# A change to a kernel

A Trainium2 kernel in raw Bass. Each change is traced through the code before it is run; then its result is given, and at the end why.

## The inputs

From the reference program:

~~~python
kernel_name = 'mk_prb_d4_jaxref_r8_c8f0d7'
~~~

The reference program's inputs, by name, type and shape:

~~~text
L0_attn_hidden_states: float32 [4, 1024, 256]
L0_attn_w_qkv: float32 [768, 256]
L0_attn_b_qkv: float32 [768]
L0_ffn_Wsh_up: float32 [2, 256, 128]
L0_ffn_Wsh_down: float32 [2, 128, 256]
L0_ffn_Wrt_up: float32 [16, 256, 128]
L0_ffn_Wrt_down: float32 [16, 128, 256]
L0_ffn_W_router: float32 [256, 16]
L1_attn_wq: float32 [256, 256]
L1_attn_wk: float32 [256, 256]
L1_attn_wv: float32 [256, 256]
L1_attn_wo: float32 [256, 256]
L1_attn_lq1: float32 [32]
L1_attn_lk1: float32 [32]
L1_attn_lq2: float32 [32]
L1_attn_lk2: float32 [32]
L1_ffn_gate_cp: float32 [2033]
L1_ffn_up_cp: float32 [2033]
L1_ffn_down_cp: float32 [2033]
L2_attn_norm1_w: float32 [256]
L2_attn_norm1_b: float32 [256]
L2_attn_norm2_w: float32 [256]
L2_attn_norm2_b: float32 [256]
L2_attn_time_decay: float32 [256]
L2_attn_time_faaaa: float32 [256]
L2_attn_Wr: float32 [256, 256]
L2_attn_Wk: float32 [256, 256]
L2_attn_Wv: float32 [256, 256]
L2_attn_Wo: float32 [256, 256]
L2_attn_time_mix_r: float32 [1, 1, 256]
L2_attn_time_mix_k: float32 [1, 1, 256]
L2_attn_time_mix_v: float32 [1, 1, 256]
L2_attn_Wcr: float32 [256, 256]
L2_attn_Wck: float32 [256, 768]
L2_attn_Wcv: float32 [768, 256]
L2_attn_cm_mix: float32 [1, 1, 256]
L2_ffn_w_gate_up: float32 [2048, 256]
L2_ffn_w_proj: float32 [256, 1024]
L3_attn_w_qkv: float32 [768, 256]
L3_attn_b_qkv: float32 [768]
L3_attn_w_out: float32 [256, 256]
L3_attn_b_out: float32 [256]
L3_ffn_gate_w: float32 [8, 256]
L3_ffn_w_up: float32 [704, 256]
L3_ffn_w_gate: float32 [704, 256]
L3_ffn_w_down: float32 [256, 704]
L3_ffn_up_A: float32 [8, 16, 256]
L3_ffn_up_B: float32 [8, 704, 16]
L3_ffn_gate_A: float32 [8, 16, 256]
L3_ffn_gate_B: float32 [8, 704, 16]
L3_ffn_down_A: float32 [8, 16, 704]
L3_ffn_down_B: float32 [8, 256, 16]
~~~

## The kernel

This version passes the check below. Parts that the changes do not touch are left out, as marked.

~~~python
import concourse.bass as bass
from concourse import mybir
from contextlib import ExitStack, contextmanager
import numpy as np
F32 = mybir.dt.float32
F16 = mybir.dt.float16
BF16 = mybir.dt.bfloat16
F32R = mybir.dt.float32r
U32 = mybir.dt.uint32
ALU = mybir.AluOpType
ACT = mybir.ActivationFunctionType
AX = mybir.AxisListType
RMAX = bass.bass_isa.ReduceOp.max
RADD = bass.bass_isa.ReduceOp.add
B, S, D = 4, 1024, 256
P = 128
H = P // 2
NT = S // P
KD = D // P
CH = 512
NC = S // CH
TC = CH // P
HD = 16
NM = 16
# ... lines 25 to 31 left out
F1 = 1024
# ... lines 33 to 40 left out
NQ = S // QT
# ... lines 42 to 64 left out
def view(ap, *dims):
    if len(dims) == 1:
        return ap
    names = " ".join(f"d{i}" for i in range(len(dims)))
# ... lines 69 to 71 left out
def begin_batch(sp, m, src, batch):
    for chunk_stored in m.stored:
        sp.wait_ge(chunk_stored, 16)
        sp.sem_clear(chunk_stored)
    sp.dma_start(m.acc[:, :, :], tiles_of(src)[:, bass.ds(batch * NT, NT), :]).then_inc(m.acc_in, 16)
    sp.dma_start(m.x[:, :, :], tiles_of(src)[:, bass.ds(batch * NT + NT, NT), :]).then_inc(m.x_in, 16)
# ... lines 78 to 80 left out
def store_sums(sp, m, dst, batch, added):
    for t in range(0, NT, TC):
        sp.wait_ge(added, t + TC)
        sp.dma_start(tiles_of(dst)[:, bass.ds(batch * NT + t, TC), :], m.acc[:, t:t + TC, :]).then_inc(m.stored[t // TC], 16)
# ... lines 85 to 96 left out
def setup_constants(nc, m, f, io):
    with stage(nc, "cleared", "selected", "psum_cleared", "tables_in", pool=True) as \
            (block, cleared, selected, psum_cleared, tables_in):
        @block.gpsimd
        def _(pool):
# ... lines 102 to 120 left out
            def place(out, compare, fill, base, pattern, channel_multiplier=1):
# ... lines 122 to 127 left out
            place(m.mask_col[:, 0, :], ALU.is_ge, NEG, 0, [[-1, P]])
            place(m.mask_col[:, 1, :], ALU.is_ge, NEG, 0, [[-1, P]])
            for j in range(2):
                for base in (0, -H) if j == 0 else (H, 0):
                    place(m.mask_row[:, j, :], ALU.not_equal, 1.0, base, [[-1, P]])
            place(m.mask_row[:, 0, H:P], ALU.is_ge, 0.0, -1, [[0, H]], 0)
            place(m.mask_row[:, 1, 0:H], ALU.is_ge, 0.0, -1, [[0, H]], 0)
            for last in (H - 1, P - 1):
                place(m.mask_row[:, 1, H:P], ALU.not_equal, 0.0, -last, [[0, H]])
                place(m.mask_row[:, 1, 0:H], ALU.not_equal, 1.0, -last, [[0, H]])
                place(m.mask_col[:, 1, :], ALU.not_equal, NEG, -last, [[0, P]])
# ... lines 139 to 149 left out
        def _(sp):
            sp.dma_start(m.x[:, :, :], rows(io.x[0])).then_inc(m.x_in, 16)
            for c in range(NC):
                sp.dma_start(m.sums[4 * B, c * CH:(c + 1) * CH, :], io.x[B, c * CH:(c + 1) * CH, :]).then_inc(m.stored[c], 16)
# ... lines 154 to 159 left out
def load_weights(nc, m, early, early_in, late=(), late_in=None):
    with nc.Block(no_gpsimd_drain=True) as block:
        @block.sync
        def _(sp):
            for i in range(0, len(early), 2):
                sp.dma_start(*early[i]).then_inc(early_in[i] if isinstance(early_in, list) else early_in, 16)
            for dst, src in late:
                sp.dma_start(dst, src).then_inc(late_in, 16)
# ... lines 168 to 171 left out
class Normalisation:
    SEMAPHORES = ("stats", "std_in", "std_done", "rstd_in", "normed", "tile_turned", "pair_stored")
    def __init__(self, m, src, dst, dst_t, sems, scale_w, scale_b, ready=None, place=0):
        self.m, self.src, self.dst, self.dst_t = m, src, dst, dst_t
        self.scale_w, self.scale_b = scale_w, scale_b
        self.ready = ready
# ... lines 178 to 189 stand in the diff
        dve.wait_ge(self.std_in, NT)
        dve.tensor_scalar(self.veps, self.var[:, :, 1], LN_EPS, None, ALU.add).then_inc(self.std_in, 1)
        dve.wait_ge(self.std_done, 1)
        dve.reciprocal(self.rstd, self.std).then_inc(self.rstd_in, 1)
        dve.wait_ge(self.rstd_in, 1)
        for t in range(NT):
            dve.tensor_scalar(self.dst[:, t, :], src[:, t, :], self.var[:, t, 0:1], self.rstd[:, t:t + 1],
                              ALU.subtract, ALU.mult).then_inc(self.normed, 1)
    def tensor(self, pe):
        for t in range(NT):
            pe.wait_ge(self.normed, t + 1)
            for k in range(KD):
                at = (2 * k + t % 2) * P
                last = pe.transpose(self.m.ps[:, self.bank + t // 2, at:at + P], self.dst[:, t, k * P:(k + 1) * P],
# ... lines 204 to 212 stand in the diff
            pair = m.ps[:, self.bank + i, :].rearrange("p (k n) -> p k n", k=KD)
            for k in range(KD):
                last = act.activation(self.dst_t[:, k, cols], pair[:, k, :], ACT.Identity,
                                      bias=self.scale_b[:, k:k + 1], scale=self.scale_w[:, k:k + 1])
            last.then_inc(self.stored, 1)
def norm_places(m, place):
    small = m.norm[:, place, :]
    return (small[:, 0:2 * NT].rearrange("p (t c) -> p t c", c=2), small[:, 2 * NT:8 * NT].rearrange("p (t c) -> p t c", c=6),
            *(small[:, i * NT:(i + 1) * NT] for i in range(8, 11)))
class NextNormalisation:
    SEMAPHORES = ("next_stats", "next_spread", "next_rooted", "next_scaled", "next_normed", "next_turned", "next_kept")
    def __init__(self, m, sems):
        self.m = m
        self.stats, self.spread, self.rooted, self.scaled, self.normed, self.turned, self.kept = sems
        self.var, self.st, self.std, self.rstd, self.veps = norm_places(m, 2)
    def vector_stats(self, dve, t):
        if t == 0:
            dve.wait_ge(self.m.x_in, 16)
        dve.bn_stats(self.st[:, t, :], self.m.x[:, t, :]).then_inc(self.stats, 1)
    def vector_spread(self, dve):
        for t in range(NT):
            dve.wait_ge(self.stats, t + 1)
            dve.bn_aggr(self.var[:, t, :], self.st[:, t, :]).then_inc(self.spread, 1)
        dve.wait_ge(self.spread, NT)
        dve.tensor_scalar(self.veps, self.var[:, :, 1], LN_EPS, None, ALU.add).then_inc(self.spread, 1)
    def scalar_root(self, act):
        act.wait_ge(self.spread, NT + 1)
        act.activation(self.std, self.veps, ACT.Sqrt).then_inc(self.rooted, 1)
    def vector_scale(self, dve):
        dve.wait_ge(self.rooted, 1)
        dve.reciprocal(self.rstd, self.std).then_inc(self.scaled, 1)
    def vector_apply(self, dve, t):
        if t == 0:
            dve.wait_ge(self.scaled, 1)
        dve.tensor_scalar(self.m.xn[:, t, :], self.m.x[:, t, :], self.var[:, t, 0:1], self.rstd[:, t:t + 1],
                          ALU.subtract, ALU.mult).then_inc(self.normed, 1)
    def tensor_turn(self, pe, i, bank):
        pe.wait_ge(self.normed, 2 * (i + 1))
        if i >= 2:
            pe.wait_ge(self.kept, i - 1)
        for k in range(KD):
            for j in range(2):
                last = pe.transpose(self.m.ps[:, bank, (2 * k + j) * P:(2 * k + j + 1) * P],
                                    self.m.xn[:, 2 * i + j, k * P:(k + 1) * P], self.m.ident[:, :])
        last.then_inc(self.turned, 1)
    def vector_keep(self, dve, i, bank):
        dve.wait_ge(self.turned, i + 1)
        dve.tensor_copy(self.m.xn_t[:, :, 2 * i * P:2 * (i + 1) * P],
                        self.m.ps[:, bank, :].rearrange("p (k n) -> p k n", k=KD)).then_inc(self.kept, 1)
    def sync_end(self, sp):
        sp.wait_ge(self.normed, NT)
        sp.sem_clear(self.m.x_in)
def first_normalisation(nc, m):
    with stage(nc, *NextNormalisation.SEMAPHORES) as (block, *sems):
        ahead = NextNormalisation(m, sems)
        @block.vector
        def _(dve):
            for t in range(NT):
                ahead.vector_stats(dve, t)
            ahead.vector_spread(dve)
            ahead.vector_scale(dve)
# ... lines 274 to 287 left out
def attention_operands(nc, m, a, wqkv, bias, table, rms, heads, vd, weights, src, batch, after=None, routed=None,
# ... lines 289 to 302 left out
    names = ["proj", "taken", "steps", "pool_done", "rotated", "hi", "stacked", "turned", "stored", "cleared",
             "rms_in", "rms_std", "squared"]
    router = None if routed is None else PairRouting if w_router.shape[2] == E3 else Routing
    with stage(nc, *names, *(router.SEMAPHORES if routed is not None else ()), pool=True) as \
            (block, proj, taken, steps, pool_done, rotated, hi, stacked, turned, stored,
             cleared, rms_in, rms_std, squared, *route_sems):
        routing = router(m, routed, w_router, route_sems) if routed is not None else None
        @block.sync
        def _(sp):
            if after is not None:
                sp.wait_ge(*after)
            begin_batch(sp, m, src, batch)
# ... lines 315 to 317 left out
        def _(pe):
            def turn(t):
                pe.wait_ge(stacked, 2 * (t + 1))
                if t >= 2:
                    pe.wait_ge(stored, t - 1)
# ... lines 323 to 329 left out
            for t in range(NT):
                if t >= 2:
                    pe.wait_ge(taken, 2 * (t - 1))
                if t == 2 and routing is not None:
                    routing.tensor_logits(pe)
                if t == 4 and routing is not None:
# ... lines 336 to 354 left out
        def _(dve):
            step = Steps(dve, steps)
            def take(t):
# ... lines 358 to 363 left out
                if bias is not None:
# ... lines 365 to 393 left out
            for t in range(NT + lag):
# ... lines 395 to 400 left out
                if routing is not None and 2 <= t < 1 + routing.PARTS:
                    routing.vector(dve, t - 2)
            if routing is not None:
                routing.vector(dve, routing.PARTS - 1, 0)
        @block.scalar
        def _(act):
            def store(t):
                act.wait_ge(turned, t + 1)
                b0 = 4 + 2 * (t % 2)
                act.activation(a.qk_t[:, :, :, t * P:(t + 1) * P].rearrange("p n j c -> p j n c"),
                               m.ps[:, b0:b0 + 2, :].bitcast(F16).rearrange("p j (n c) -> p j n c", c=P),
                               ACT.Copy).then_inc(stored, 1)
# ... lines 413 to 430 left out
            for t in range(NT + lag):
# ... lines 432 to 435 left out
                if t >= lag:
                    store(t - lag)
# ... lines 438 to 443 left out
                if routing is not None and t == routing.EXP_AT:
# ... lines 445 to 498 left out
        before = [i for i in range(n) if self.banks[i] == self.banks[n]]
# ... lines 500 to 507 left out
        _, g, j, qt, c = self.items[n]
# ... lines 509 to 544 left out
        _, g, j, qt, c = self.items[n]
# ... lines 546 to 569 left out
def attention(nc, m, a, maps, width, wout, out_scale, batch, store=None, routed=None):
# ... lines 571 to 580 left out
    spaced = [(step, j, half) for j in range(TC) for step, half in
              [("turn", half) for half in range(halves)] + ([("back", 0), ("project", 0)] if wout is not None else [])]
    finishing = {groups * TC // per_block + lag + 1 + i: place for i, place in enumerate(spaced)}
    in_a_row = [(step, k - d) for k in range(TC + 2) for step, d in (("project", 2), ("turn", 0), ("back", 1))
                if 0 <= k - d < TC and (wout is not None or step == "turn")]
# ... lines 586 to 595 left out
    with stage(nc, "scored", "exped", "masked", "summed", "evac", "turned", "steps", "given", "y_turned", "y_stored",
               "projected", "added", *(NextNormalisation.SEMAPHORES if store is not None else ()),
               pool=routed is not None) as \
            (block, scored, exped, masked, summed, evac, turned, steps, given, y_turned, y_stored, projected, added,
             *next_sems):
        ahead = NextNormalisation(m, next_sems) if store is not None else None
        if routed is not None:
# ... lines 603 to 614 left out
        def _(sp):
            if store is not None:
                sp.sem_clear(m.acc_in)
                ahead.sync_end(sp)
                store_sums(sp, m, store, batch, added)
        @block.tensor
        def _(pe):
# ... lines 622 to 650 left out
            def turn(t, half):
                c, j = divmod(t, TC)
                u = halves * t + half
                if j == 0:
                    pe.wait_ge(evac, groups * (c + 1))
                    if c == 0 and half == 0 and ahead is not None:
                        pe.wait_ge(ahead.kept, NT // 2)
# ... lines 658 to 687 left out
            for block in range(n_blocks + lag):
# ... lines 689 to 697 left out
                if ahead is not None and 0 <= block - NEXT_TURN < NT // 2:
# ... lines 699 to 706 left out
        def _(act):
            for v in range(pairs * n_units):
                n = v // pairs
                q0 = first_query(n)
                if ahead is not None and v == 2 * NEXT_ROOT:
# ... lines 712 to 849 left out
def gated_ffn(nc, m, f, wg, wu, wd, batch, store):
    ni = F1 // P
    units = NC * ni
    with stage(nc, "x_high", "x_low", "upped", "silued", "gated", "high", "low", "downed", "added",
               *NextNormalisation.SEMAPHORES) as \
            (block, x_high, x_low, upped, silued, gated, high, low, downed, added, *next_sems):
        ahead = NextNormalisation(m, next_sems)
# ... lines 857 to 899 left out
        def _(act):
# ... lines 901 to 904 left out
            def split(n):
                c, i = divmod(n, ni)
                act.wait_ge(gated, n + 1)
                act.activation(f.h[:, 0, c % 2, i, :], f.inter[:, n % 3, :], ACT.Copy).then_inc(high, 1)
            split_x(0)
            for n in range(units):
# ... lines 911 to 914 left out
                if n >= 1:
                    split(n - 1)
# ... lines 917 to 920 left out
            split(units - 1)
        @block.vector
        def _(dve):
# ... lines 924 to 929 left out
            def split(n):
                c, i = divmod(n, ni)
                dve.wait_ge(high, n + 1)
                dve.tensor_tensor(f.h[:, 1, c % 2, i, :], f.inter[:, n % 3, :], f.h[:, 0, c % 2, i, :].bitcast(F32),
                                  ALU.subtract).then_inc(low, 1)
# ... lines 935 to 941 left out
            for n in range(units):
# ... lines 943 to 948 left out
                if n >= 1:
                    split(n - 1)
# ... lines 951 to 954 left out
                if 2 <= n < 2 + NT:
                    ahead.vector_stats(dve, n - 2)
                if n == 2 + NT:
                    ahead.vector_spread(dve)
                if n == units - 4:
                    ahead.vector_scale(dve)
# ... lines 961 to 963 left out
            split(units - 1)
# ... lines 965 to 967 left out
class Routing:
# ... lines 969 to 995 left out
    def scalar(self, act):
        act.wait_ge(self.shifted, 1)
        act.activation(self.f.prob[:, :, :], self.f.prob[:, :, :], ACT.Exp).then_inc(self.exped, 1)
    def vector(self, dve, part, bank=None):
# ... lines 1000 to 1033 left out
        if part == 4:
# ... lines 1035 to 1043 left out
            step(dve.scalar_tensor_tensor(f.place[:, :, :], first.unsqueeze(1).broadcast_to([P, NT, E_RT]), float(P),
                                          ranks, ALU.mult, ALU.add))
            for r in range(2):
                dve.tensor_tensor(f.one_hot[:, r, :, :], f.one_hot[:, r, :, :], f.place[:, :, :],
# ... lines 1048 to 1057 left out
def experts(nc, m, f, a, w_all, w_dram, weights):
    pairs = SLOT_TILES // 2
    groups = pairs // 2
    with stage(nc, "upped", "gelued", "downed", "added", "slots_in_0", "slots_in_1", "slots_in_2",
               "slots_in_3", "weights_in_0", "weights_in_1", "weights_in_2", "weights_in_3", "turned", "turn_kept", "tile_upped", "tile_gelued", "tile_downed", "kept",
               *MaximumPass.SEMAPHORES, pool=True) as \
            (block, upped, gelued, downed, added, slots_in_0, slots_in_1, slots_in_2, slots_in_3,
             weights_in_0, weights_in_1, weights_in_2, weights_in_3, turned,
             turn_kept, tile_upped, tile_gelued, tile_downed, kept, *sems):
# ... lines 1067 to 1069 left out
        ahead = 4 * AHEAD
# ... lines 1071 to 1078 left out
        def _(pe):
# ... lines 1080 to 1117 left out
            def tile_down(i, half):
                if half == 0:
                    pe.wait_ge(tile_gelued, i + 1)
                    if i >= 2:
                        pe.wait_ge(kept, i - 1)
# ... lines 1123 to 1154 left out
        def _(act):
# ... lines 1156 to 1162 left out
            for i in range(pairs + 2):
# ... lines 1164 to 1175 left out
                if i >= 2:
# ... lines 1177 to 1181 left out
                    act.activation(f.made[:, g % 2, 2 * (n % 2):2 * (n % 2) + 2, :].rearrange("p i d -> p (i d)"),
                                   m.ps[:, 2 + n % 2, :], ACT.Copy).then_inc(kept, 1)
# ... lines 1184 to 1203 left out
        def _(pool):
            forget(pool, m.combined_in)
            pool.wait_ge(*weights)
            for r in range(2):
                for t in range(NT):
                    pool.indirect_dma_start(m.slots_x[:, :], bass.IndirectOffsetOnAxis(f.slot[:, r, t:t + 1], 0),
                                            m.xn[:, t, :], None).then_inc(m.scattered, 16)
            pool.wait_ge(m.scattered, 16 * 2 * NT)
        @block.sync
        def _(sp):
# ... lines 1214 to 1230 left out
            for i in range(pairs + 2):
# ... lines 1232 to 1239 left out
                if i >= 3 and i % 2 == 1:
                    g = (i - 2) // 2
                    sp.wait_ge(kept, 2 * (g + 1))
                    sp.dma_start(slots_of(m.slots_y, g), f.made[:, g % 2, :, :]).then_inc(m.made_stored[g % 2], 16)
            mp.sync_end(sp)
def spline_weights(nc, m, f, io, wg, wu, wd):
    nt = F1 // P
    ring = f.basis.shape[1]
    with stage(nc, "windows_in", "basis_in_0", "basis_in_1", "basis_in_2", "basis_in_3", "formed", "spread", "steps",
               "turned", "stored", "split", pool=True) as \
            (block, windows_in, basis_in_0, basis_in_1, basis_in_2, basis_in_3, formed, spread, steps, turned, stored,
             split):
# ... lines 1252 to 1256 left out
        for n, (kind, t) in enumerate(tiles):
            if kind == "gu":
                for w, win in ((wg, f.win[:, 0, t, :]), (wu, f.win[:, 1, t, :])):
                    units.append((n, win, [part[:, :, t * P:(t + 1) * P] for part in w]))
            else:
                h, c = divmod(t, 4)
                units.append((n, f.win[:, 2, t, :], [part[:, 2 * c:2 * c + 2, h * P:(h + 1) * P] for part in wd]))
        @block.sync
        def _(sp):
# ... lines 1266 to 1270 left out
            for n, (kind, t) in enumerate(tiles):
                if n >= ring:
                    sp.wait_ge(turned, max(i for i, u in enumerate(units) if u[0] == n - ring) + 1)
                src = basis_gu[t] if kind == "gu" else basis_d[t // 4][t % 4]
                sp.dma_start(f.basis[:, n % ring, :, :], src).then_inc(basis_in[n % ring], 16)
# ... lines 1276 to 1297 left out
        def _(pe):
            for i, (n, win, out) in enumerate(units):
                if i >= 4:
                    pe.wait_ge(stored, 2 * (i - 3))
# ... lines 1302 to 1316 left out
        def _(act):
            for i, (n, win, out) in enumerate(units):
                act.wait_ge(turned, i + 1)
                turned_w = m.ps[:, i % 4, 0:D].rearrange("p (k n) -> p k n", k=KD)
                if i >= 2:
                    act.wait_ge(split, i - 1)
                act.activation(out[0], turned_w, ACT.Copy).then_inc(stored, 1)
                act.activation(f.whole[:, i % 2, :, :], turned_w, ACT.Copy).then_inc(stored, 1)
        @block.gpsimd
        def _(pool):
            for i, (n, win, out) in enumerate(units):
                pool.wait_ge(stored, 2 * (i + 1))
                pool.tensor_tensor(out[1], f.whole[:, i % 2, :, :], out[0].bitcast(F32), ALU.subtract).then_inc(split, 1)
def lambda_scalar(nc, m, f, io):
    n = 2 * HD
    with stage(nc, "lam_in", "steps", "dots", "exped") as (block, lam_in, steps, dots, exped):
        @block.sync
        def _(sp):
            for i, src in enumerate((io.lq1, io.lk1, io.lq2, io.lk2)):
                sp.dma_start(f.lqk[:, i, :], src.partition_broadcast(P)).then_inc(lam_in, 16)
# ... lines 1337 to 1350 left out
def ternary_weights(nc, m, f, wgu, wp, parts_in, parts_done):
    parts = f.raw.shape[1]
    ng = f.raw.shape[2] // GROUP
    with stage(nc, "steps", "ready", "turned", "stored") as (block, steps, ready, turned, stored):
        @block.vector
        def _(dve):
# ... lines 1357 to 1359 left out
            for i in range(parts):
# ... lines 1361 to 1374 left out
                dve.sem_inc(ready, 1)
        ngu = 2 * F1 // P
        rows_of = lambda t: f.q1[:, t // (ngu // 2), t % (ngu // 2) * D:(t % (ngu // 2) + 1) * D]
        turns, outs, part_of = [], [], []
        for i in range(2):
            for k in range(KD):
                for t in range(ngu // 2 * i, ngu // 2 * (i + 1), 4):
                    turns += [rows_of(u)[:, k * P:(k + 1) * P] for u in range(t, t + 4)]
                    outs.append(wgu[:, k, t * P:(t + 4) * P].rearrange("p (i n) -> p i n", n=P))
                    part_of.append(i)
        for h in range(D // P):
            for j in range(0, F1 // P, 4):
                turns += [f.q1[:, 2, h * F1 + u * P:h * F1 + (u + 1) * P] for u in range(j, j + 4)]
                outs.append(wp[:, j:j + 4, h * P:(h + 1) * P])
                part_of.append(2)
        @block.tensor
        def _(pe):
            for u in range(len(outs)):
                pe.wait_ge(ready, part_of[u] + 1)
                if u >= 4:
                    pe.wait_ge(stored, u - 3)
# ... lines 1396 to 1400 left out
        def _(act):
            for u in range(len(outs)):
                act.wait_ge(turned, u + 1)
                act.activation(outs[u], m.ps[:, u % 4, :].bitcast(BF16)[:, 0:4 * P].rearrange("p (i n) -> p i n", n=P),
                               ACT.Copy).then_inc(stored, 1)
# ... lines 1406 to 1418 left out
def mixed_with_last(dve, step, out, h_t, mix, omix, j):
    for k in range(KD):
        step(dve.tensor_scalar(out[:, k, :], h_t[:, k, 0:S], omix[:, j, k:k + 1], None, ALU.mult))
        ins = dve.scalar_tensor_tensor(out[:, k, :], h_t[:, k, 1:S + 1], mix[:, j, k:k + 1], out[:, k, :],
                                       ALU.mult, ALU.add)
# ... lines 1424 to 1437 stand in the diff
             x_high, x_low, pair_in, silued, joined, high, low, square, square_summed, ffn_downed,
# ... lines 1439 to 1445 stand in the diff
            return {"up": n + 2 * (n // ni), "squares": 8 + 10 * n, "down": 9 + 10 * n}[kind]
        def pair(kind, n):
            return 2 * (turn_of(kind, n) % 2)
        def chunk(c):
            return slice(c * CH, (c + 1) * CH)
        @block.sync
        def _(sp):
            begin_batch(sp, m, fetch, batch)
# ... lines 1454 to 1456 left out
            for t, (done, count) in ((0, (mix_added, TC)), (TC, (ffn_added, NT))):
                sp.wait_ge(done, count)
                sp.dma_start(tiles_of(store)[:, bass.ds(batch * NT + t, TC), :], m.acc[:, t:t + TC, :]
                             ).then_inc(m.stored[t // TC], 16)
        @block.tensor
        def _(pe):
            def pair_free(kind, n):
# ... lines 1464 to 1469 left out
                elif i == ni:
                    pe.wait_ge(ms_in, c + 1)
                else:
                    pe.wait_ge(ffn_added, TC * (c + 1))
            def ffn_up(n):
                c, i = divmod(n, ni)
                pair_free("up", n)
                if i == 0:
                    pe.wait_ge(x_low, KD * (c + 1))
                for j, wt in enumerate((wg, wu)):
                    terms = [(k, q) for k in range(KD) for q in range(2)]
                    for k, q in terms:
                        last = pe.matmul(m.ps[:, pair("up", n) + j, :], wt[:, k, i * P:(i + 1) * P],
                                         f.x[:, q, k, chunk(c)], start=(k, q) == terms[0], stop=(k, q) == terms[-1])
                last.then_inc(pair_in, 1)
            def ffn_squares(c):
                pair_free("squares", c)
                pe.wait_ge(square_summed, (ni - 1) * (c + 1))
                for j in range(TC):
                    last = pe.matmul(m.ps[:, pair("squares", c), j:j + 1], f.acc[:, c, j * P:(j + 1) * P],
                                     m.ones_col[:, 0:1], start=True, stop=True)
                last.then_inc(sumsq, 1)
            def ffn_down(c):
# ... lines 1493 to 1498 stand in the diff
                                         f.h[:, q, i, j * P:(j + 1) * P], wd[:, i, :],
                                         start=(i, q) == terms[0], stop=(i, q) == terms[-1])
                last.then_inc(ffn_downed, 1)
            def project(n):
                name, wt, j = order[n]
# ... lines 1504 to 1515 left out
            def out(t):
# ... lines 1517 to 1519 left out
                for k in range(KD):
                    last = pe.matmul(m.ps[:, 4 + t % 4, 0:D], f.st[:, k, t * P:(t + 1) * P], w.wo[:, k, :],
# ... lines 1522 to 1541 left out
            def mix_down(t):
# ... lines 1543 to 1545 left out
                else:
                    pe.wait_ge(scaled, t - 1)
                if j == 0:
                    pe.wait_ge(squared, nf * (c + 1))
                for i in range(nf):
                    last = pe.matmul(m.ps[:, 4 + t % 2, 0:D], f.kc[:, c, i, j * P:(j + 1) * P], w.wcv[:, i, :],
                                     start=(i == 0), stop=(i == nf - 1))
# ... lines 1553 to 1562 stand in the diff
            project(2)
            ffn_up(6)
            ffn_up(7)
            for t in range(NT):
                out(t)
# ... lines 1568 to 1570 left out
            ffn_up(8)
            ffn_up(9)
            for t in range(NT):
                mix_gate(t)
            ffn_up(10)
            for n in range(2 * nf):
                mix_up(n)
                if n % 4 == 3:
                    ffn_up(11 + n // 4)
            for t in range(NT):
                mix_down(t)
                if t in (1, 3):
                    ffn_up(14 + t // 2)
# ... lines 1584 to 1590 left out
        def _(act):
# ... lines 1592 to 1594 left out
            def silu(n):
                act.wait_ge(pair_in, n + 1)
                if n >= 2:
                    act.wait_ge(joined, n - 1)
                act.activation(f.gate[:, n % 2, :], m.ps[:, pair("up", n), :], ACT.Silu).then_inc(silued, 1)
            def split(n):
                c, i = divmod(n, ni)
                act.wait_ge(joined, n + 1)
                if c >= 1:
                    act.wait_ge(ffn_downed, c)
                act.activation(f.h[:, 0, i, :], f.inter[:, n % 3, :], ACT.Copy).then_inc(high, 1)
                if i >= 3:
                    act.wait_ge(square_summed, (ni - 1) * c + i - 2)
                if i == 0 and c >= 1:
                    act.wait_ge(square_summed, (ni - 1) * c)
                act.activation(f.acc[:, c, :] if i == 0 else f.sq[:, i % 2, :], f.inter[:, n % 3, :],
                               ACT.Square).then_inc(square, 1)
            def roots(c):
                act.wait_ge(ms_in, c + 1)
                act.activation(root[:, c * TC:(c + 1) * TC], ms[:, c * TC:(c + 1) * TC], ACT.Sqrt).then_inc(rms_done, 1)
            def keep_k(u):
                act.wait_ge(proj, u + 1)
                act.activation(f.kk[:, u // 2, chunk(u % 2)], m.ps[:, 4 + u, :], ACT.Copy).then_inc(k_kept, 1)
            def keep_r(u):
                act.wait_ge(proj, 8 + u + 1)
                act.activation(f.rs[:, u // 2, chunk(u % 2)], m.ps[:, 4 + u, :], ACT.Sigmoid).then_inc(r_kept, 1)
            def mix_square(n):
# ... lines 1622 to 1638 stand in the diff
            silu(5)
            for u in range(4):
                keep_r(u)
            split(5)
            silu(6)
            split(6)
            silu(7)
            split(7)
# ... lines 1647 to 1651 left out
            silu(8)
            silu(9)
            split(8)
            split(9)
            silu(10)
            split(10)
            for n in range(2 * nf):
                mix_square(n)
                if n % 4 == 3:
                    silu(11 + n // 4)
                    split(11 + n // 4)
                if n == 4:
                    ahead.scalar_root(act)
            for i in (14, 15):
# ... lines 1666 to 1671 stand in the diff
            def mix(n):
                j = order[n][2] if n < 3 else 3
                mixed_with_last(dve, step, f.mix[:, j % 3, :, :], f.h_t, w.mix, w.omix, j).then_inc(mixed, 1)
            def join(n):
                dve.wait_ge(silued, n + 1)
                if n >= 3:
                    dve.wait_ge(low, n - 2)
                    dve.wait_ge(square, n - 2)
                dve.tensor_tensor(f.inter[:, n % 3, :], f.gate[:, n % 2, :], m.ps[:, pair("up", n) + 1, :],
                                  ALU.mult).then_inc(joined, 1)
            def mean_squares(c):
                cols = slice(c * TC, (c + 1) * TC)
                dve.wait_ge(sumsq, c + 1)
                dve.tensor_scalar(ms[:, cols], m.ps[:, pair("squares", c), 0:TC], 1.0 / F1, RMS_EPS, ALU.mult,
                                  ALU.add).then_inc(ms_in, 1)
                dve.wait_ge(rms_done, c + 1)
                step(dve.reciprocal(inv[:, cols], root[:, cols]))
            def ffn_add(c):
                dve.wait_ge(ffn_downed, c + 1)
                for j in range(TC):
                    t = c * TC + j
                    dve.wait_ge(*((rest_added, t + 1) if c == 0 else (mix_added, t + 1)))
                    dve.scalar_tensor_tensor(m.acc[:, t, :], m.ps[:, pair("down", c) + j // 2, (j % 2) * D:(j % 2 + 1) * D],
                                             inv[:, t:t + 1], m.acc[:, t, :], ALU.mult, ALU.add).then_inc(ffn_added, 1)
            def mix_add(t):
                dve.wait_ge(downed, t + 1)
                if t >= 2:
                    dve.wait_ge(mix_added, t - 1)
                tmp = f.tmp[:, t % 2, :]
                dve.tensor_tensor(tmp, f.sg[:, t, :], m.ps[:, 4 + t % 2, 0:D], ALU.mult).then_inc(scaled, 1)
                dve.wait_ge(scaled, t + 1)
# ... lines 1703 to 1713 stand in the diff
            mix(2)
            join(3)
            join(4)
            for u in range(4):
                dve.wait_ge(proj, 4 + u + 1)
# ... lines 1719 to 1722 left out
            for k in range(KD):
                step(dve.tensor_tensor_scan(f.st[:, k, :], w.decay[:, k:k + 1].broadcast_to([P, S]), f.kk[:, k, :],
                                            0.0, ALU.mult, ALU.add))
                step(dve.scalar_tensor_tensor(f.st[:, k, 0:1], f.kk[:, k, 0:1], w.bonus[:, k:k + 1], f.st[:, k, 0:1],
                                              ALU.mult, ALU.add))
                join(5 + k)
            for k in range(KD):
                dve.wait_ge(r_kept, 2 * (k + 1))
                dve.tensor_tensor(f.st[:, k, :], f.st[:, k, :], f.rs[:, k, :], ALU.mult).then_inc(wkv, 1)
            join(7)
            for t in range(NT):
                dve.wait_ge(outed, t + 1)
                dve.tensor_tensor(m.xn[:, t, :], m.xn[:, t, :], m.ps[:, 4 + t % 4, 0:D], ALU.add).then_inc(summed, 1)
            third.vector(dve)
            for t in range(NT):
                if t == 0:
                    dve.wait_ge(m.acc_in, 16)
                dve.tensor_tensor(m.acc[:, t, :], m.acc[:, t, :], m.xn[:, t, :], ALU.add).then_inc(rest_added, 1)
            mean_squares(0)
            ffn_add(0)
            dve.wait_ge(third.stored, NT // 2)
            mix(3)
            for n in range(8, 11):
                join(n)
            for t in range(NT):
                ahead.vector_stats(dve, t)
            ahead.vector_spread(dve)
            join(11)
            ahead.vector_scale(dve)
            join(12)
            for t in range(NT // 2):
                ahead.vector_apply(dve, t)
            join(13)
            for t in range(NT // 2, NT):
                ahead.vector_apply(dve, t)
            for t in range(NT):
                mix_add(t)
                if t in (1, 3):
                    join(14 + t // 2)
                if t == 2:
# ... lines 1763 to 1768 stand in the diff
        def _(pool):
            def split_x(c):
                for k in range(KD):
                    pool.wait_ge(x_high, KD * c + k + 1)
                    pool.tensor_tensor(f.x[:, 1, k, chunk(c)], m.xn_t[:, k, chunk(c)], f.x[:, 0, k, chunk(c)].bitcast(F32),
                                       ALU.subtract).then_inc(x_low, 1)
            pool.memset(f.h_t[:, :, 0:1], 0.0).then_inc(first_column, 1)
# ... lines 1776 to 1787 left out
class PairRouting:
# ... lines 1789 to 1791 left out
    def __init__(self, m, f, w_router, sems):
        self.m, self.f, self.w_router = m, f, w_router
        (self.logits, self.steps, self.shifted, self.maxes, self.maxes_turned, self.maxes_spread, self.maxes_all,
         self.lowered, self.exped, self.sums, self.sums_all, self.spread, self.turned, self.kept, self.ones_set) = sems
# ... lines 1796 to 1811 left out
    def tensor_spread(self, pe, kind):
        m, f = self.m, self.f
        for r in range(2):
            for c in range(NC):
# ... lines 1816 to 1821 left out
                if n >= 4:
                    pe.wait_ge(self.kept, n - 3)
# ... lines 1824 to 1827 left out
    def scalar(self, act):
        tw = self.f.tw[:, :, :]
        act.wait_ge(self.lowered, 1)
        act.activation(tw, tw, ACT.Exp).then_inc(self.exped, 1)
    def scalar_keep(self, act, kind):
        m, f = self.m, self.f
        for r in range(2):
            for c in range(NC):
                n = 4 * kind + 2 * r + c
                act.wait_ge(self.turned, n + 1)
                act.activation((f.oh, f.wb)[kind][:, r, c * CH:(c + 1) * CH], m.ps[:, n % 4, :],
                               ACT.Copy).then_inc(self.kept, 1)
    def gpsimd(self, pool):
        pool.memset(self.f.ones[:, :], 1.0).then_inc(self.ones_set, 1)
    def vector(self, dve, part, bank=None):
        m, f = self.m, self.f
        tw = f.tw[:, :, :]
        if part == 0:
            self.step = Steps(dve, self.steps)
            dve.wait_ge(self.logits, 1)
            dve.tensor_copy(f.lg[:, :, :], m.ps[:, 1, D:D + NT * E3].rearrange("p (t e) -> p t e", e=E3)
                            ).then_inc(self.shifted, 1)
            dve.wait_ge(self.shifted, 1)
            for t in range(NT):
                dve.max(f.top[:, t, :], f.lg[:, t, :]).then_inc(self.steps, 1)
            self.step.count += NT
        step = self.step
        if part == 1:
            dve.wait_ge(self.steps, step.count)
            dve.tensor_reduce(f.red[:, 0:2], f.top[:, :, 0:2].rearrange("p t r -> p r t"), AX.X,
                              ALU.max).then_inc(self.maxes, 1)
            for t in range(NT):
                dve.max_index(f.idx[:, t, :], f.top[:, t, :], f.lg[:, t, :]).then_inc(self.steps, 1)
            step.count += NT
        if part == 2:
            dve.wait_ge(self.maxes_turned, 1)
            step(dve.reduce_max(f.red_all[0:2, 0:1], m.ps[0:2, 0, 0:P], AX.X))
            dve.tensor_scalar(f.diag[0:2, :], m.ident[0:2, 0:2], f.red_all[0:2, 0:1], None,
                              ALU.mult).then_inc(self.maxes_spread, 1)
            step(dve.tensor_copy(f.idxf[:, :, :], f.idx[:, :, :]))
            self.one_hot(dve, 0)
            dve.wait_ge(self.maxes_all, 1)
            dve.tensor_tensor(tw, f.top[:, :, 0:2], m.ps[:, 1, 0:2].unsqueeze(1).broadcast_to([P, NT, 2]),
                              ALU.subtract).then_inc(self.lowered, 1)
            self.one_hot(dve, 1)
            dve.wait_ge(self.exped, 1)
            dve.tensor_reduce(f.red[:, 2:4], tw.rearrange("p t r -> p r t"), AX.X, ALU.add).then_inc(self.sums, 1)
            dve.wait_ge(self.sums_all, 1)
            step(dve.reciprocal(f.red[:, 0:2], m.ps[:, 2, 0:2]))
            step(dve.tensor_tensor(tw, tw, f.red[:, 0:2].unsqueeze(1).broadcast_to([P, NT, 2]), ALU.mult))
            for r in range(2):
                for t in range(NT):
                    dve.tensor_copy(f.wx[:, r, t, :], f.tw[:, t, r:r + 1].broadcast_to([P, P])).then_inc(self.spread, 1)
# ... lines 1881 to 1885 left out
def lora_experts(nc, m, f, w, a, out_bias, weights):
    with stage(nc, "low_in", "low_read", "low_made", "firsts", "seconds", "silued", "gated", "weighted", "mixed",
# ... lines 1888 to 1893 left out
        for n in range(units):
            slots += [("first", n), ("second", n)]
# ... lines 1896 to 1904 left out
        def _(pe):
# ... lines 1906 to 1928 left out
            def second(n):
# ... lines 1930 to 1967 left out
            for n in range(units):
                first(n)
                if n >= 1:
                    second(n - 1)
                mp.tensor_share(pe, ("second", n))
# ... lines 1973 to 1976 left out
            second(units - 1)
# ... lines 1978 to 1981 left out
        def _(act):
            def silu(n, r):
                act.wait_ge((firsts, seconds)[r], n + 1)
                if n >= 1:
                    act.wait_ge(gated, 2 * (n - 1) + r + 1)
                act.activation(f.s[:, r, :], part(n, 0), ACT.Silu).then_inc(silued, 1)
            for n in range(units):
                silu(n, 0)
                silu(n, 1)
        @block.vector
        def _(dve):
# ... lines 1993 to 2031 left out
            for n in range(units):
# ... lines 2033 to 2035 left out
                mp.vector_share(dve, ("second", n))
# ... lines 2037 to 2063 left out
def program(nc, io, out):
    with ExitStack() as ctx:
        def sb(name, shape, dt=F32):
            return ctx.enter_context(nc.sbuf_tensor(name, shape, dt))
# ... lines 2068 to 2071 left out
        m.xn = sb("xn", [P, NT, D])
        m.xn_t = sb("xn_t", [P, KD, S])
        m.sums = nc.dram_tensor("sums", (4 * B + 1, S, D), F32, kind="Internal").ap()
        into = [m.sums[i * B:(i + 1) * B + 1, :, :] for i in range(4)]
        m.acc_in = ctx.enter_context(nc.semaphore("sums_in"))
        m.x_in = ctx.enter_context(nc.semaphore("next_in"))
        m.stored = [ctx.enter_context(nc.semaphore(f"sums_stored_{c}")) for c in range(NC)]
# ... lines 2079 to 2103 left out
        def place(name, words, dt=F32):
# ... lines 2105 to 2109 left out
        with place("arena0", ARENA) as arena:
# ... lines 2111 to 2128 left out
            late = [(w_all.rearrange("p (e n) -> p e n", n=EXPERT), io.w_experts0[0:E_SH].rearrange("e p n -> p e n")),
                    (m.sums[0:B, :, :], io.x[0:B, :, :]),
# ... lines 2131 to 2143 left out
            f.place = ar.take(NT, E_RT)
# ... lines 2145 to 2154 left out
            for b in range(B):
                attention_operands(nc, m, a, wqkv, bqkv, 0, False, NM, HD, (early_in, early_done), into[0], b,
                                   (late_in, late_done), f, wroute)
                experts(nc, m, f, a, w_all, io.w_experts0, (late_in, late_done))
                attention(nc, m, a, 4, 32, None, 1.0, b, store=into[1], routed=f)
        fixed, split = 3 * KD * D + KD * D + 4 * NM * HD, 6 * KD * F1
        rest = ARENA - fixed - split
        with place("arena1", fixed) as arena, place("weight_parts1", split, F32R) as parts:
# ... lines 2163 to 2167 left out
            wg = [ar.take(KD, F1, dtype=F32R) for _ in range(2)]
            wu = [ar.take(KD, F1, dtype=F32R) for _ in range(2)]
            wd = [ar.take(F1 // P, D, dtype=F32R) for _ in range(2)]
# ... lines 2171 to 2175 left out
            with place("making1", rest) as making:
                f = Memory()
                ar = Arena(making)
                f.win = ar.take(3, F1 // P, NSEG)
# ... lines 2180 to 2185 left out
                spline_weights(nc, m, f, io, wg, wu, wd)
                lambda_scalar(nc, m, f, io)
            for b in range(B):
                with place(f"attention1_{b}", rest) as data:
                    a = attention_memory(m, Arena(data), NM // 2, 2 * HD, NM // 2, 6)
                    attention_operands(nc, m, a, wqkv, None, turn, True, NM // 2, 2 * HD, (early_in, early_done), into[1], b)
                    attention(nc, m, a, 2, 64, wo, 1.0 - LAMBDA_INIT, b)
                with place(f"ffn1_{b}", rest - FFN_PARTS) as data, place(f"ffn_parts1_{b}", FFN_PARTS, F32R) as parts:
                    gated_ffn(nc, m, gated_memory(data, parts), wg, wu, wd, b, into[2])
        fixed, split = 9760 - 2 * NT * D, 3 * KD * F1
        rest = ARENA - fixed - split
        with place("arena2", fixed) as arena, place("weights2", split, F32R) as parts:
# ... lines 2198 to 2204 left out
            w.td, w.tf, w.decay, w.bonus, w.n1w, w.n1b, w.n2w, w.n2b = (ar.take(KD) for _ in range(8))
            ar = Arena(parts)
            wgu = ar.take(KD, 2 * F1, dtype=F32R)
            wp = ar.take(F1 // P, D, dtype=F32R)
            late = [(w.wr, rows(io.wr2)), (w.wk, rows(io.wk2)), (w.wv, rows(io.wv2)), (w.wo, rows(io.wo2)),
# ... lines 2210 to 2212 left out
                    (w.td, io.td), (w.tf, io.tf), (w.n1w, io.n1w),
                    (w.n1b, io.n1b), (w.n2w, io.n2w), (w.n2b, io.n2b)]
            with place("making2", rest) as making:
# ... lines 2216 to 2227 left out
                early += [(f.raw[:, 2, h * F1:(h + 1) * F1], io.w_proj[h * P:(h + 1) * P, :]) for h in range(2)]
                load_weights(nc, m, early, [raw_in[i] for i in range(3) for h in range(2)], late, late_in)
                late_done += 16 * len(late)
                ternary_weights(nc, m, f, wgu, wp, raw_in, 32)
            time_mix_scalars(nc, m, w, (late_in, late_done))
            with place("mixes2", rest - MIXING_PARTS) as data, place("ffn_parts2", MIXING_PARTS, F32R) as parts:
# ... lines 2234 to 2237 left out
                f.h_t = ar.take(KD, S + 1)
                f.mix = ar.take(3, KD, S)
                f.rs = ar.take(KD, S)
                st_place = ar.at
                f.st = ar.take(KD, S)
# ... lines 2243 to 2246 left out
                f.kk = Arena(data, n_place).take(KD, S)
                f.sg = Arena(data, n_place).take(NT, D)
                f.kc = Arena(data, st_place - 3 * KD * S).take(NC, F2 // P, CH)
                f.tmp = Arena(data, st_place).take(2, D)
                ar = Arena(parts)
# ... lines 2252 to 2258 stand in the diff
            bqkv = ar.take(3 * D)
            wo = ar.take(KD, D)
            bo = ar.take(D)
            w = Memory()
            w.up = ar.take(KD, M3 * P)
# ... lines 2264 to 2292 left out
            f.oh = ar.take(2, S)
            f.wb = ar.take(2, S)
# ... lines 2295 to 2298 left out
            f.m0 = ar.take(2, S)
            f.md = ar.take(2, S)
# ... lines 2301 to 2307 left out
            for b in range(B):
                attention_operands(nc, m, a, wqkv, bqkv, 1, False, NM, HD, (early_in, early_done), into[3], b,
                                   None, f, w.route)
                lora_experts(nc, m, f, w, a, bo, (late_in, late_done))
                attention(nc, m, a, 4, 32, wo, 1.0, b, store=out)
        with nc.Block() as block:
            @block.sync
            def _(sp):
                for chunk_stored in m.stored:
# ... lines 2317 to 2323 left out
def spline_grid(n_ctrl):
    t = np.linspace(0.0, n_ctrl - 1.0, F1 * D, dtype=np.float64)
    i = np.clip(np.floor(t).astype(np.int64), 0, n_ctrl - 2)
    f = (t - i).astype(np.float32).astype(np.float64)
    i = i.reshape(F1, D)
    f = f.reshape(F1, D)
    parts = [0.5 * (-f + 2 * f ** 2 - f ** 3), 0.5 * (2 - 5 * f ** 2 + 3 * f ** 3),
             0.5 * (f + 4 * f ** 2 - 3 * f ** 3), 0.5 * (-f ** 2 + f ** 3)]
    basis = np.zeros((NSEG, F1, D))
    o, h = np.indices((F1, D))
# ... lines 2334 to 2337 left out
def lay_out(v):
# ... lines 2339 to 2350 left out
    o["cos0"], o["sin0"] = rotation_tables(1.0, S)
    o["cos1"], o["sin1"] = (np.tile(np.repeat(x, 2, axis=0).ravel(), 2) for x in rotation_tables(-1.0, NM // 2))
    o["cos3"], o["sin3"] = rotation_tables(1.0, S)
# ... lines 2354 to 2362 left out
    for n, key in (("mix_r", "time_mix_r"), ("mix_k", "time_mix_k"), ("mix_v", "time_mix_v"), ("mix_c", "cm_mix"),
                   ("td", "time_decay"), ("tf", "time_faaaa"), ("n1w", "norm1_w"), ("n1b", "norm1_b"),
# ... lines 2365 to 2389 left out
def kernel(**inputs):
# ... lines 2391 to 2397 left out
    out = nc.dram_tensor("out", (B, S, D), F32, kind="ExternalOutput").ap()
# ... lines 2399 to 2401 left out
~~~

## The check

Each version is built for the chip and then run in the instruction-level simulator with its race detector on. The run must end, and the outputs must be finite and agree with the reference within bounds. A version can fail by a data race, a semaphore race, a deadlock, NaN or inf, wrong values, a read of memory that it has not written, or a refusal by the build. The simulator fills memory that was never written with NaN and refuses most reads of bytes that still belong to an earlier tile.

## Change 1, to the kernel above

~~~diff
--- before.py
+++ after.py
@@ -178,12 +178,16 @@
         self.bank = 4
         self.stats, self.std_in, self.std_done, self.rstd_in, self.normed, self.turned, self.stored = sems
         self.var, self.st, self.std, self.rstd, self.veps = norm_places(m, place)
+    def vector_stats(self, dve, t):
+        if self.ready is not None:
+            dve.wait_ge(self.ready, t + 1)
+        dve.bn_stats(self.st[:, t, :], self.src[:, t, :]).then_inc(self.stats, 1)
     def vector(self, dve):
+        for t in range(NT):
+            self.vector_stats(dve, t)
+        self.vector_scale(dve)
+    def vector_scale(self, dve):
         src = self.src
-        for t in range(NT):
-            if self.ready is not None:
-                dve.wait_ge(self.ready, t + 1)
-            dve.bn_stats(self.st[:, t, :], src[:, t, :]).then_inc(self.stats, 1)
         for t in range(NT):
             dve.wait_ge(self.stats, t + 1)
             dve.bn_aggr(self.var[:, t, :], self.st[:, t, :]).then_inc(self.std_in, 1)
@@ -204,9 +208,13 @@
                                     self.m.ident[:, :])
             last.then_inc(self.turned, 1)
     def scalar(self, act):
-        m = self.m
+        self.scalar_root(act)
+        self.scalar_store(act)
+    def scalar_root(self, act):
         act.wait_ge(self.std_in, NT + 1)
         act.activation(self.std, self.veps, ACT.Sqrt).then_inc(self.std_done, 1)
+    def scalar_store(self, act):
+        m = self.m
         for i in range(NT // 2):
             act.wait_ge(self.turned, 2 * (i + 1))
             cols = slice(2 * i * P, 2 * (i + 1) * P)
@@ -1424,14 +1432,14 @@
         if k == 0:
             step(ins)
     return ins
-def mixing_layer(nc, m, f, w, wg, wu, wd, batch, fetch, store):
+def mixing_layer(nc, m, f, w, wg, wu, wd, batch, fetch, store, begun, begin):
     ni, nf = F1 // P, F2 // P
     norm_names = Normalisation.SEMAPHORES
     n_norm = len(norm_names)
     with stage(nc, "mixed", "steps", "proj", "k_kept", "kv_made", "r_kept", "wkv", "outed", "summed", "rest_added",
                "gate_in", "gated", "upped", "squared", "downed", "scaled", "mix_added",
                "x_high", "x_low", "pair_in", "silued", "joined", "high", "low", "square", "square_summed", "ffn_downed",
-               "ffn_added", "sumsq", "ms_in", "rms_done", "first_column", *[f"{n}_{i}" for i in range(2) for n in norm_names],
+               "ffn_added", "sumsq", "ms_in", "rms_done", "first_column", *[f"{n}_{i}" for i in range(3) for n in norm_names],
                *NextNormalisation.SEMAPHORES, pool=True) as \
             (block, mixed, steps, proj, k_kept, kv_made, r_kept, wkv, outed, summed, rest_added,
              gate_in, gated, upped, squared, downed, scaled, mix_added,
@@ -1439,7 +1447,8 @@
              ffn_added, sumsq, ms_in, rms_done, first_column, *norm_sems):
         second = Normalisation(m, m.xn, f.n, f.h_t[:, :, 1:S + 1], norm_sems[0:n_norm], w.n1w, w.n1b, place=1)
         third = Normalisation(m, m.xn, f.n, f.h_t[:, :, 1:S + 1], norm_sems[n_norm:2 * n_norm], w.n2w, w.n2b, ready=summed)
-        ahead = NextNormalisation(m, norm_sems[2 * n_norm:])
+        coming = Normalisation(m, m.xn, m.x, f.h_t[:, :, 1:S + 1], norm_sems[2 * n_norm:3 * n_norm], w.n1w, w.n1b, place=1)
+        ahead = NextNormalisation(m, norm_sems[3 * n_norm:])
         ms, root, inv = (m.small[:, i * NT:(i + 1) * NT] for i in range(3))
         order = (("k", w.wk, 1), ("v", w.wv, 2), ("r", w.wr, 0))
         def turn_of(kind, n):
@@ -1493,6 +1502,10 @@
                 pair_free("down", c)
                 pe.wait_ge(low, ni * (c + 1))
                 for j in range(TC):
+                    if c == 1 and j == TC // 2 and begin:
+                        pe.wait_ge(ahead.kept, NT // 2)
+                        pe.wait_ge(scaled, NT)
+                        coming.tensor(pe)
                     terms = [(i, q) for i in range(ni) for q in range(2)]
                     for i, q in terms:
                         last = pe.matmul(m.ps[:, pair("down", c) + j // 2, (j % 2) * D:(j % 2 + 1) * D],
@@ -1553,10 +1566,14 @@
                 last.then_inc(downed, 1)
             ffn_up(0)
             ffn_up(1)
-            second.tensor(pe)
+            if not begun:
+                second.tensor(pe)
             ffn_up(2)
-            ffn_up(3)
+            if not begun:
+                ffn_up(3)
             project(0)
+            if begun:
+                ffn_up(3)
             ffn_up(4)
             project(1)
             ffn_up(5)
@@ -1622,17 +1639,23 @@
                 act.wait_ge(upped, n + 1)
                 act.activation(f.kc[:, n // nf, n % nf, :], m.ps[:, 4 + n % 4, :], ACT.Square).then_inc(squared, 1)
             split_x(0)
-            second.scalar(act)
+            if not begun:
+                second.scalar(act)
             silu(0)
             silu(1)
             split_x(1)
             split(0)
             split(1)
+            if begun:
+                silu(2)
+                split(2)
             for u in range(4):
                 keep_k(u)
-            silu(2)
+            if not begun:
+                silu(2)
             silu(3)
-            split(2)
+            if not begun:
+                split(2)
             split(3)
             silu(4)
             split(4)
@@ -1666,6 +1689,9 @@
                 silu(i)
                 split(i)
             roots(1)
+            if begin:
+                coming.scalar_root(act)
+                coming.scalar_store(act)
         @block.vector
         def _(dve):
             step = Steps(dve, steps)
@@ -1703,11 +1729,14 @@
                 if t < TC:
                     dve.wait_ge(ffn_added, t + 1)
                 dve.tensor_tensor(m.acc[:, t, :], m.acc[:, t, :], tmp, ALU.add).then_inc(mix_added, 1)
-            second.vector(dve)
-            join(0)
-            dve.wait_ge(second.stored, NT // 2)
+            if not begun:
+                second.vector(dve)
+                join(0)
+                dve.wait_ge(second.stored, NT // 2)
             dve.wait_ge(first_column, 1)
             mix(0)
+            if begun:
+                join(0)
             join(1)
             mix(1)
             join(2)
@@ -1763,6 +1792,11 @@
                     dve.wait_ge(x_low, KD * NC)
                 if 2 <= t < 2 + NT // 2:
                     ahead.vector_keep(dve, t - 2, 6 + t % 2)
+                if begin:
+                    coming.vector_stats(dve, t)
+            if begin:
+                dve.wait_ge(ahead.kept, NT // 2)
+                coming.vector_scale(dve)
             mean_squares(1)
             ffn_add(1)
         @block.gpsimd
@@ -2252,7 +2286,7 @@
                 f.x = ar.take(2, KD, S, dtype=F32R)
                 f.h = ar.take(2, F1 // P, CH, dtype=F32R)
                 for b in range(B):
-                    mixing_layer(nc, m, f, w, wgu[:, :, 0:F1], wgu[:, :, F1:2 * F1], wp, b, into[2], into[3])
+                    mixing_layer(nc, m, f, w, wgu[:, :, 0:F1], wgu[:, :, F1:2 * F1], wp, b, into[2], into[3], b > 0, b + 1 < B)
         with place("arena3", ARENA) as arena:
             ar = start(arena)
             wqkv = ar.take(KD, 3 * D)
~~~

### Trace

1. The hunks in order.
 - `Normalisation.vector` is split into `vector_stats` and `vector_scale`.
 - `Normalisation.scalar` is split into `scalar_root` and `scalar_store`.
 - `mixing_layer` takes `begun` and `begin`, and its stage holds three groups of seven `Normalisation` semaphores instead of two.
 - `coming` is new: source `m.xn`, intermediate `m.x`, result `f.h_t[:, :, 1:S+1]`, norm place 1, banks 4 to 7. `ahead` takes its semaphores from `3 * n_norm`.
 - PE `ffn_down(1)` gets `coming.tensor` at `j == TC // 2`.
 - With `begun`, PE skips `second.tensor` and moves `ffn_up(3)` behind `project(0)`.
 - With `begun`, ACT skips `second.scalar` and moves `silu(2)`, `split(2)` ahead of `keep_k`.
 - ACT's tail gains `coming.scalar_root` and `coming.scalar_store` after `roots(1)`.
 - With `begun`, DVE skips `second.vector` and puts `join(0)` behind `mix(0)`.
 - DVE's mix loop gains `coming.vector_stats(dve, t)`. After the loop come a wait on `ahead.kept` and `coming.vector_scale`, ahead of `mean_squares(1)`.
 - The call passes `b > 0, b + 1 < B`.

2. The method split. For `second` and `third`, `vector` still issues eight `bn_stats`, then eight `bn_aggr`, `veps`, the reciprocal and the eight applies. With `ready=summed`, each `bn_stats` of `third` still waits for `summed >= t + 1`. `scalar` still waits for `std_in >= 9`, takes the root, then stores. Both existing uses keep their order.

3. Semaphore slices and count. Norm groups occupy 0:7, 7:14 and 14:21, and `ahead` gets 21:28, seven names as its unpacking needs. The stage now names 10 + 7 + 10 + 5 = 32, plus 21, plus 7, which is 60. The Trainium skill gives 256 semaphores per core, of which some are reserved, and nothing printed suggests that seven more exceed the rest.

4. Batch 0 has `begun = False` and `begin = True`, since 1 < 4. Its head keeps the old order: `second.tensor`, `ffn_up(2)`, `ffn_up(3)`, `project(0)` on PE, and `second.vector`, `join(0)`, `mix(0)` on DVE. Only the tail changes in this batch.

5. New read of `m.xn` by `coming.vector_stats`. Could `bn_stats` of tile 0 or 7 read before `ahead.vector_apply` has landed? All eight applies stand on DVE ahead of the mix loop. `mix_add(0)` then issues the multiply with `.then_inc(scaled, 1)` and executes `dve.wait_ge(scaled, t + 1)`. That multiply stands behind every apply in DVE's FIFO, so its completion and the final add lie between writer and reader. The Trainium skill reports that an intervening DVE op or a semaphore removes the stale read. The first read is covered by that wait.

6. Norm place 1. `coming` writes `st` slots that `second` used at the start of batch 0. `second`'s `bn_aggr` instructions all fed `std_in`, on which `second` waited for NT before going on. The old reads are finished long before the mix loop.

7. PSUM banks 4 to 7. `mix_down` uses `4 + t % 2`, and `ahead`'s transposes use the banks that `vector_keep(dve, t - 2, 6 + t % 2)` reads, 6 and 7. PE waits for `ahead.kept >= 4` and `scaled >= 8` before `coming.tensor`. The first covers DVE's reads of banks 6 and 7, the second its reads of banks 4 and 5. The FFN down pair lies in banks 0 to 3. No bank conflict shows here.

8. Intermediate `m.x`. `ahead.vector_apply` reads it, and `coming.vector_scale` overwrites it after `dve.wait_ge(ahead.kept, NT // 2)`. `kept = 4` follows `turned = 4`, which follows `ahead.normed >= 8`, so all reads are over.

9. Now the round trip between DVE and ACT in batch 0's tail. DVE's order after the mix loop is:
 - `dve.wait_ge(ahead.kept, NT // 2)`
 - `coming.vector_scale(dve)`
 - `mean_squares(1)`
 - `ffn_add(1)`
 Inside `vector_scale`, eight `bn_aggr` bring `std_in` to 8 and the `veps` instruction brings it to 9. Then comes `dve.wait_ge(self.std_done, 1)`. Who raises `coming.std_done`? Only `act.activation(self.std, self.veps, ACT.Sqrt).then_inc(self.std_done, 1)` in `coming.scalar_root(act)`.

10. ACT's order in the tail is `silu(14)`, `split(14)`, `silu(15)`, `split(15)`, `roots(1)`, and then `coming.scalar_root(act)`. `roots(1)` begins with `act.wait_ge(ms_in, c + 1)`, so it needs `ms_in >= 2`. Increments of `ms_in` come from the `tensor_scalar` in `mean_squares(c)`, one for each call. `mean_squares(0)` ran before `mix(3)` and left 1. The second comes from `mean_squares(1)`, which stands on DVE behind `coming.vector_scale`.

11. Does the cycle close? DVE waits for `coming.std_done >= 1`, which needs ACT past `roots(1)`. ACT waits for `ms_in >= 2`, which needs DVE past `vector_scale`. Could another engine raise `ms_in`? PE only waits on it in `pair_free`, and the printed increment is DVE's alone. Could a hidden line call `mean_squares(1)` earlier? The printed tail calls it there, and the lines around the new block, from `if t == 2:` to `ffn_add(1)`, are all printed. The wait is closed on every schedule. ACT and DVE fetch in program order, so neither can pass its wait.

12. PE in the same state. `ffn_down(1)` issues j = 0 and 1, then `coming.tensor` waits for `normed >= 1`. That increment belongs to the applies behind `std_done`, so PE stops too. It is a further waiter, not a way out. `ffn_squares(1)` can at most supply `sumsq`, which does not help, because DVE never reaches the wait on `sumsq >= 2`.

13. The remaining places, for batches 1 to 3. `f.h_t` would hold the stored result from the batch before, and column 0 is still set by `pool.memset` with `first_column`. `mix(3)`, the late printed reader of `f.h_t`, feeds `mixed` well before `coming.scalar_store` could write. The reordered `silu(2)`, `split(2)` and `ffn_up(3)` run only with `begun`, which is not reached.

14. Weighing. Reads of `m.xn`, reuse of `m.x`, norm place 1 and banks 4 to 7 are ordered before the stop. The certain fault is the cycle of steps 9 to 11 in batch 0, between `dve.wait_ge(self.std_done, 1)` and `roots(1)`'s `act.wait_ge(ms_in, c + 1)`. The forecast is a deadlock at the end of the first mixing layer.

Verdict before the run: it deadlocks (chance of passing: 2 in 100).

### Result

The version deadlocked.

~~~text
DeadlockException: Deadlock detected!
simulate(): machine quiescent with 61 timeline(s) still parked — deadlock:
  core 0 I-27027: parked on SemWait { wait: SyncWait { sync_type: semaphore, id: 137, ant_name: Some("ffn_added"), wait_mode: sem_ge_imm, wait_value: Some(8), wait_reg: None }, receive_overhead_ns: 0 }
  core 0 I-27545: parked on SemWait { wait: SyncWait { sync_type: semaphore, id: 172, ant_name: Some("normed_2"), wait_mode: sem_ge_imm, wait_value: Some(1), wait_reg: None }, receive_overhead_ns: 29 }
~~~

## Trying a fix

Steps 9 to 12 found this cycle. `normed_2 >= 1` is PE's wait in `coming.tensor` (step 12); `ffn_added >= 8` is SP's last store wait, behind the blocked `ffn_add(1)`. ACT must issue `coming.scalar_root` before `roots(1)`, matching DVE's order.

~~~diff
--- before.py
+++ after.py
@@ -1689,7 +1689,8 @@
                 silu(i)
                 split(i)
+            if begin:
+                coming.scalar_root(act)
             roots(1)
             if begin:
-                coming.scalar_root(act)
                 coming.scalar_store(act)
         @block.vector
~~~

ACT's root now needs only `std_in >= 9`, which DVE supplies before waiting for `std_done`. DVE then reaches `mean_squares(1)`, and `roots(1)` answers it; `coming.tensor` gets its applies. No count or space changes. The remaining risk is the `begun` path, now reached for the first time: a left-out line may still wait on `second`, or the moved FFN units may meet another order fault. The printed orders show none. Chance of passing: 83 in 100.

The patched version passed the check.

The pass confirms that the moved root breaks the cycle and that the `begun` path, batches 1 to 3, holds in the simulator; the patched version was not run on a chip. The patch cures the fault and gives up no part of the change. "ACT must issue" is too strong: calling `mean_squares(1)` before `coming.vector_scale(dve)` on DVE would also align the orders, and would likely serve, though `ffn_squares(1)`'s call is left out.

## Why change 1 failed

The deciding rule is that each queue meets its waits in program order, so two engines that exchange twice have to meet both exchanges in compatible orders. Before the change the tail held one exchange only, `ms_in` and `rms_done`: DVE went from the mix loop straight to `mean_squares(1)`, which fed `roots(1)`. The Trainium skill calls the ScalarE and VectorE queues strict FIFO and names unsatisfiable semaphore waits as a cause of hangs, so a chip should hang too (inferred, not run).

The trace in hindsight. The forecast was right. Steps 9 to 11 decided it, and step 12 foretold the parked PE wait. Recounted: 60 semaphore names, `std_in` 9, `ms_in` 1 of 2. The patched version keeps the accesses of steps 5 to 8, so its pass supports in the simulator that they are ordered, and it reaches the `begun` path that step 13 left unreached. Step 7 inferred the banks of `ahead`'s transposes from the printed `vector_keep` call, because their calls on PE are left out; this has no effect on the verdict.

To carry over. When a two-engine exchange is inserted into two existing instruction queues, list the waits and increments of both queues in order beside the exchange already there (here `ms_in` and `rms_done`). Check that both engines meet the two exchanges in an order that leaves no cycle.
